# A change to a kernel

A Trainium2 kernel in raw Bass. Each change is traced through the code before it is run; then its result is given, and at the end why.

## The inputs

The reference program's inputs, by name, type and shape:

~~~text
x: float32 [50000, 64]
src: int32 [25000]
dst: int32 [25000]
edge_attr_4: float32 [25000, 4]
edge_type_32: int32 [25000]
node_vec: float32 [50000]
L0_gnn_weight: float32 [32, 64, 64]
L0_gnn_E_per_rel: int32 [32]
L1_gnn_W: float32 [64, 64]
L1_gnn_gamma: float32 [64]
L1_gnn_beta: float32 [64]
L2_gnn_We_k: float32 [64, 1, 64]
L2_gnn_We_b: float32 [1, 64]
L2_gnn_Ws_k: float32 [64, 64]
L2_gnn_Ws_b: float32 [64]
L2_gnn_Wr_k: float32 [64, 1, 64]
L2_gnn_Wr_b: float32 [1, 64]
L2_gnn_Wa_k: float32 [64, 1]
L2_gnn_Wa_b: float32 [1]
L3_gnn_W: float32 [64, 64]
L3_gnn_We: float32 [3, 64]
L3_gnn_be: float32 [64]
L3_gnn_Wpre: float32 [192, 64]
L3_gnn_bpre: float32 [64]
L3_gnn_Wpost: float32 [832, 64]
L3_gnn_bpost: float32 [64]
L3_gnn_Wih: float32 [64, 192]
L3_gnn_bih: float32 [192]
L3_gnn_Whh: float32 [64, 192]
L3_gnn_bhh: float32 [192]
~~~

## The kernel

This version passes the check below. Parts that the changes do not touch are left out, as marked.

~~~python
from contextlib import ExitStack
import concourse.bass as bass
from concourse import mybir
F32 = mybir.dt.float32
BF16 = mybir.dt.bfloat16
I32 = mybir.dt.int32
ALU = mybir.AluOpType
ACT = mybir.ActivationFunctionType
AX = mybir.AxisListType
P = 128
D = 64
EPS = 1e-5
LIMIT = 1e38
FAR = float(1 << 20)
def gnn_kernel(nc, x, src, dst, attr, etype, node_vec, w0, w1, gamma, beta,
               we_k, we_b, ws_k, ws_b, wr_k, wr_b, wa_k, wa_b,
               w3, w3e, b3e, wpre, bpre, wpost, bpost, wih, bih, whh, bhh, out, debug=None):
    N = x.shape[0]
    E = src.shape[0]
    PAIR = 8 * P
    HALF = PAIR // 2
    NPAIR = -(-E // PAIR)
    EP = NPAIR * PAIR
    RQ = EP // 256
    NREL = w0.shape[0]
    assert N % (NPAIR * 80) == 0 and NPAIR % 2 == 1 and NREL == 32 and N % 1000 == 0 and RQ <= P
    UNITS = N // 1000
    HIN = 2 * -(-N // 512)
    HP = HIN // 2
    ROUNDS = (NPAIR - 3) // 2
    with ExitStack() as ctx:
        def sb(name, shape, dt=F32):
            return ctx.enter_context(nc.sbuf_tensor(name, shape, dt))
        def dram(name, shape, dt=F32):
            return nc.dram_tensor(name, shape, dt).ap()
        sems = {}
        def sem(name):
            if name not in sems:
                sems[name] = nc.alloc_semaphore(name=name.replace(" ", "_"))
            return sems[name]
        def stage_over():
            nc.clear_and_free_semaphores(list(sems.values()))
            sems.clear()
# ... lines 44 to 50 stand in the diff
            for i in range(2 * ROUNDS, NPAIR):
# ... lines 52 to 57 stand in the diff
        att_d = dram("att_d", (EP, 4))
        same_prev_d = dram("same_prev_d", (EP,), BF16)
        same_next_d = dram("same_next_d", (EP,), BF16)
        thi_d = dram("thi_d", (EP,), BF16)
        tlo_d = dram("tlo_d", (EP,), BF16)
        lim_d = dram("lim_d", (EP,), BF16)
        rcnt_d = dram("rcnt_d", (EP,))
        amp_d = dram("amp_d", (EP,))
        att_amp_d = dram("att_amp_d", (EP,))
        ew_d = dram("ew_d", (EP,))
        comp_d = dram("comp_d", (4, EP))
        where_d = dram("where_d", (HIN * 256, 1), I32)
        ta = dram("ta", (N + EP, D))
        tb = dram("tb", (N + EP, D))
        def flat(t, p):
            return t.rearrange("(p c) -> p c", p=p)
        def edge_rows(t, i):
            return t[N:N + EP, :].rearrange("(a p c) d -> p a (c d)", p=P, c=8)[:, bass.ds(i, 1), :] \
                .rearrange("p a c -> p (a c)")
        def node_rows(t, i):
            return t[0:N, :].rearrange("(a p c) d -> p a (c d)", a=NPAIR, p=80)[:, bass.ds(i, 1), :] \
                .rearrange("p a c -> p (a c)")
        ident = sb("ident", [P, P])
        ones = sb("ones", [P, P])
        XD = sb("XD", [P, NPAIR * 512])
        HH = sb("HH", [P, NPAIR * 512])
        LI = sb("LI", [P, NPAIR, 3, 8], I32)
        IX = sb("IX", [P, NPAIR * 8], I32)
        LASTF = sb("LASTF", [P, NPAIR * 8])
        RCL = sb("RCL", [P, NPAIR * 8])
# ... lines 88 to 90 left out
        (C_EPS, C_NLIM, C_ATT, C_WEB, C_WAB, C_SGN, C_PRE, C_SPRE, C_POST, C_Z, C_R, C_IN, C_HN,
         C_DZ, C_DR, C_DIN, C_AVG, C_RAVG, C_ONE, C_G0, C_G1, C_G2, C_G3, C_L0, C_L1,
         C_EMPTY, C_TWO, C_C) = range(28)
        def col(n, a=0, b=P):
            return cols[a:b, n:n + 1]
        PS = [ctx.enter_context(nc.psum_tensor(f"ps{n}", [P, 512], F32)) for n in range(8)]
        W0S = sb("W0S", [P, 4, 4, D])
# ... lines 98 to 105 left out
        G = [sb(f"G{k}", [P, 8, D]) for k in range(2)]
        XG = [sb(f"XG{k}", [P, 8, D]) for k in range(2)]
        MG = [sb(f"MG{k}", [P, 8], I32) for k in range(2)]
        ST = [sb(f"ST{k}", [P, 2, 8], I32) for k in range(2)]
# ... lines 110 to 115 left out
        TY = [sb(f"TY{k}", [P, 2, 1024], BF16) for k in range(2)]
# ... lines 117 to 120 left out
        def rows(t):
            return t.rearrange("p (c d) -> p c d", d=D)
# ... lines 123 to 126 left out
        with nc.Block() as block:
            @block.gpsimd
            def _(pool):
# ... lines 130 to 132 left out
                nc.gpsimd.memset(ident[:], 0.0).then_inc(sem("ident zero"), 1)
                nc.gpsimd.memset(ones[:], 1.0)
                pool.wait_ge(sem("ident zero"), 1)
                nc.gpsimd.affine_select(out=ident[:], in_=ident[:], compare_op=ALU.not_equal, fill=1.0,
                                        base=0, pattern=[[-1, P]], channel_multiplier=1)
            @block.sync
            def _(sp):
                s = sem("lists copied")
                sp.dma_start(flat(src_d[0:E], 125), flat(src, 125)).then_inc(s, 16)
                sp.dma_start(flat(dst_d[1:E + 1], 125), flat(dst, 125)).then_inc(s, 16)
# ... lines 143 to 180 left out
        halves = (XD, HH)
# ... lines 182 to 196 left out
        with nc.Block() as block:
# ... lines 198 to 223 left out
            def _(act):
                with act.If(act.value_load(unsorted[0:1, 0:1]) != 0):
                    act.wait_ge(sem("lists loaded"), 64)
                    for h in range(2):
                        for n, t in enumerate((*lists, lists[0])):
                            nc.scalar.activation(mixed[h][:, :, n], t[:, h * P:(h + 1) * P], ACT.Copy).then_inc(sem("interleaved"), 1)
                        nc.scalar.activation(mixed_attrs[h], attrs_of[h], ACT.Copy).then_inc(sem("interleaved"), 1)
                    act.wait_ge(sem("sorted loaded"), 32)
                    for h in range(2):
                        for n, t in enumerate(lists):
                            nc.scalar.activation(t[:, h * P:(h + 1) * P], mixed[h][:, :, n], ACT.Copy).then_inc(sem("separated"), 1)
                        nc.scalar.activation(attrs_of[h], mixed_attrs[h], ACT.Copy).then_inc(sem("separated"), 1)
            @block.vector
            def _(dve):
                with dve.If(dve.value_load(unsorted[0:1, 0:1]) != 0):
# ... lines 239 to 243 left out
                    for h in range(2):
                        with dve.Fori(0, COLS // 2) as c:
                            n = c + h * (COLS // 2)
                            here = halves[h][:, bass.ds(c * P, P)]
                            nc.vector.tensor_tensor(mine, here, ident[:], ALU.mult).then_inc(sem("mine"), 1)
# ... lines 249 to 251 left out
                            nc.vector.scalar_tensor_tensor(out=ties, in0=here, scalar=key, in1=earlier,
                                                           op0=ALU.is_equal, op1=ALU.mult).then_inc(sem("ties"), 1)
# ... lines 254 to 268 left out
            def _(pool):
                with pool.If(pool.value_load(unsorted[0:1, 0:1]) != 0):
# ... lines 271 to 274 left out
                    pool.sem_inc(sem("rank free"), 1)
                    pool.wait_ge(sem("records landed"), 32)
                    for h in range(2):
                        with pool.Fori(0, COLS // 2) as c:
                            n = c + h * (COLS // 2)
                            nc.gpsimd.tensor_copy(record, records[h][:, bass.ds(c, 1), :].rearrange("p a k -> p (a k)")).then_inc(sem("record staged"), 1)
                            pool.wait_ge(sem("record staged"), n + 1)
                            pool.wait_ge(sem("ranked"), n + 1)
                            pool.sem_inc(sem("record turn"), 1)
                            nc.gpsimd.indirect_dma_start(sorted_d, bass.IndirectOffsetOnAxis(ap=rank_i, axis=0), record, None).then_inc(sem("record moved"), 16)
                            pool.wait_ge(sem("record moved"), 16 * n + 16)
                            pool.sem_inc(sem("rank free"), 1)
                    pool.sem_inc(sem("records moved"), 1)
# ... lines 288 to 312 left out
        with nc.Block() as block:
# ... lines 314 to 322 left out
                sp.wait_ge(sem("flags"), 10)
# ... lines 324 to 341 left out
            def _(dve):
                dve.wait_ge(sem("rows loaded"), 96)
                f = sem("flags")
# ... lines 345 to 400 left out
                def turned(n, half):
# ... lines 402 to 431 left out
                pe.wait_ge(sem("flags"), 10)
# ... lines 433 to 498 left out
        HOT_LO = [TY[k][:].rearrange("p a (b l) -> p (a b) l", l=256) for k in range(2)]
# ... lines 500 to 502 left out
        upto, before = words(G[1])[:, 0:P], words(G[1])[0:HP, P:P + HP]
# ... lines 504 to 507 left out
        with nc.Block() as block:
# ... lines 509 to 526 left out
            def _(sp):
# ... lines 528 to 531 left out
                for a in range(2):
                    sp.dma_start(flat(where_d[a * HP * 256:(a + 1) * HP * 256, :].rearrange("n o -> (n o)"), HP),
                                 where_i[:, a * 256:(a + 1) * 256]).then_inc(sem("where written"), 16)
                sp.wait_ge(sem("where written"), 32)
# ... lines 536 to 541 left out
            def _(pe):
                for i in range(NPAIR):
                    pe.wait_ge(sem("hot"), 16 * i + 16)
                    for c in range(8):
                        for a in range(2):
                            ins = nc.tensor.matmul(PS[6 + a][:, 0:HIN], HOT_LO[i % 2][:, c, a * P:(a + 1) * P], hot_hi(i % 2, c),
                                                   start=(i + c == 0), stop=(i == NPAIR - 1 and c == 7))
                    ins.then_inc(sem("counted"), 1)
                pe.wait_ge(sem("orders"), 2)
                pe.wait_ge(sem("histogram"), 2)
                for hf in range(2):
# ... lines 553 to 560 left out
                    nc.tensor.transpose(PS[3][0:HP, o + P:o + 2 * P], high, ident[:]).then_inc(sem("cumulated"), 1)
# ... lines 562 to 569 left out
                nc.tensor.transpose(PS[0][0:D, 192:196], t_e3[:], ident[0:4, 0:4]).then_inc(sem("products"), 1)
# ... lines 571 to 574 left out
                nc.tensor.matmul(PS[1][:, 384:385], t_ws2[:], t_web[:], start=True, stop=True).then_inc(sem("products"), 1)
                pe.wait_ge(sem("factors"), 2)
                nc.tensor.transpose(PS[2][0:D, 0:64], t_w3p[:, 128:192], i64).then_inc(sem("products"), 1)
                pe.wait_ge(sem("factors"), 3)
                nc.tensor.matmul(PS[3][0:D, 0:192], t_ut, t_wih[:], start=True, stop=True).then_inc(sem("products"), 1)
# ... lines 580 to 582 left out
                nc.tensor.matmul(PS[5][:, 0:1], ident[:], t_bias[:, 0:1], start=True, stop=True).then_inc(sem("products"), 1)
# ... lines 584 to 589 left out
            def _(dve):
# ... lines 591 to 599 left out
                for h in range(2):
                    for k in range(4):
                        nc.vector.memset(col(C_G0 + k, h * D, (h + 1) * D), float(2 * k + h)).then_inc(sem("constants"), 1)
                    for m in range(2):
                        nc.vector.memset(col(C_L0 + m, h * D, (h + 1) * D), float(2 * m + h)).then_inc(sem("constants"), 1)
# ... lines 605 to 614 left out
                for i in range(NPAIR):
                    if i >= 2:
                        dve.wait_ge(sem("counted"), i - 1)
                    for c in range(8):
                        n = 8 * i + c
                        nc.vector.tensor_scalar(HOT_LO[i % 2][:, c, :], numbers, lo_f[:, n:n + 1], None, ALU.is_equal).then_inc(sem("hot"), 1)
                        nc.vector.tensor_scalar(hot_hi(i % 2, c), numbers[:, 0:HIN], hi_f[:, n:n + 1], None, ALU.is_equal).then_inc(sem("hot"), 1)
                dve.wait_ge(sem("counted"), NPAIR)
# ... lines 623 to 655 left out
                dve.wait_ge(sem("products"), 1)
# ... lines 657 to 667 left out
                dve.wait_ge(sem("products"), 2)
                nc.vector.tensor_copy(t_w3p, PS[1][0:D, 64:256]).then_inc(f, 1)
                dve.wait_ge(sem("products cleared"), 13)
                for h in range(2):
                    q = slice(h * D, (h + 1) * D)
                    i64 = ident[q, q]
# ... lines 674 to 700 left out
                dve.wait_ge(sem("products"), 3)
                nc.vector.tensor_copy(t_ut, PS[2][0:D, 0:64]).then_inc(f, 1)
                dve.wait_ge(sem("products"), 4)
                nc.vector.tensor_copy(t_gin, PS[3][0:D, 0:192]).then_inc(b, 1)
                dve.wait_ge(sem("products"), 5)
# ... lines 706 to 719 left out
        FL = [sb(f"FL{k}", [P, 512], BF16) for k in range(2)]
        S = sb("S", [P, 512])
        CR = sb("CR", [P, 2])
        MASKED = [[big[2 * h + k // 2][:, (k % 2) * 512:(k % 2 + 1) * 512] for k in range(4)] for h in range(2)]
        CHOSEN = [[big[4 + h][:, m * 512:(m + 1) * 512] for m in range(2)] for h in range(2)]
        def load_flags(sp, t, flags, i, name):
            for h in range(2):
                sp.dma_start(t[h * D:(h + 1) * D, :],
                             flags[bass.ds(i * PAIR + h * HALF, HALF)].rearrange("(o c) -> o c", o=1)
                             .broadcast_to([D, HALF])).then_inc(sem(name), 16)
        def ln_sum(dve, t, k, name, i, bias=False):
            v = t
            if bias:
                nc.vector.tensor_tensor(Y[k][:], t, bcd(CB[:]), ALU.add).then_inc(sem(name + " y"), 1)
                dve.wait_ge(sem(name + " y"), i + 1)
                v = Y[k][:]
            nc.vector.tensor_reduce(SM[k][:, 0, :], v, AX.X, ALU.add).then_inc(sem(name + " sum"), 1)
            dve.wait_ge(sem(name + " sum"), i + 1)
            nc.vector.scalar_tensor_tensor(out=XC[k][:], in0=bc8(SM[k][:, 0, :]), scalar=-1.0 / D, in1=v,
                                           op0=ALU.mult, op1=ALU.add).then_inc(sem(name + " centred"), 1)
        def ln_square(act, k, name, i):
            act.wait_ge(sem(name + " centred"), i + 1)
            nc.scalar.activation(SQ[k][:], XC[k][:], ACT.Square).then_inc(sem(name + " squares"), 1)
        def ln_var(dve, k, name, i):
            dve.wait_ge(sem(name + " squares"), i + 1)
            nc.vector.tensor_reduce(SM[k][:, 1, :], SQ[k][:], AX.X, ALU.add).then_inc(sem(name + " var"), 1)
        def ln_rstd(act, k, name, i):
            act.wait_ge(sem(name + " var"), i + 1)
            nc.scalar.activation(SM[k][:, 2, :], SM[k][:, 1, :], ACT.Ln, scale=1.0 / D, bias=col(C_EPS)).then_inc(sem(name + " log"), 1)
            act.wait_ge(sem(name + " log"), i + 1)
            nc.scalar.activation(SM[k][:, 3, :], SM[k][:, 2, :], ACT.Exp, scale=-0.5).then_inc(sem(name + " rstd"), 1)
        def ln_out(dve, k, name, i, twice=False):
            dve.wait_ge(sem(name + " rstd"), i + 1)
            for c in range(2 if twice else 1):
                nc.vector.scalar_tensor_tensor(out=H[k][:, :, c, :] if twice else H[k][:].rearrange("p a b d -> p (a b d)")[:, 0:512].rearrange("p (c d) -> p c d", d=D),
                                               in0=XC[k][:], scalar=0.0, in1=bc8(SM[k][:, 3, :]),
                                               op0=ALU.max, op1=ALU.mult).then_inc(sem(name + " h"), 1)
        def hrow(k, j):
            return H[k][:].rearrange("p a b d -> p (a b d)")[:, j * P:(j + 1) * P]
        def scan_pair(dve, out, flags, data, carry, name, n):
            for h in range(2):
                q = slice(h * D, (h + 1) * D)
                o = slice((1 - h) * D, (2 - h) * D)
                nc.vector.tensor_tensor_scan(out[q, :], flags[q, :], data[q, :], carry[q, 0:1], ALU.mult, ALU.add).then_inc(sem(name), 1)
                dve.wait_ge(sem(name), n + 2 * h + 1)
                nc.vector.tensor_copy(carry[o, 0:1], out[q, 511:512]).then_inc(sem(name), 1)
                dve.wait_ge(sem(name), n + 2 * h + 2)
        with nc.Block() as block:
# ... lines 768 to 878 stand in the diff
        RU = [big[k][:, 512:1024] for k in range(2)]
        H2 = [big[2 + k][:, 0:512] for k in range(2)]
        def gather_stage(act, i, k, name):
            nc.scalar.activation(ST[k][:, 0, :], IX[:, bass.ds(i * 8, 8)], ACT.Copy).then_inc(sem(name + " staged"), 1)
        def gather(pool, i, k, name, table):
            pool.wait_ge(sem(name + " staged"), i + 1)
            pool.sem_inc(sem(name + " turn"), 1)
            for c in range(8):
                nc.gpsimd.indirect_dma_start(G[k][:, c, :], None, table, bass.IndirectOffsetOnAxis(ap=ST[k][:, 0, c:c + 1], axis=0)).then_inc(sem(f"{name} landed {k}"), 16)
        def turn_rows(pe, k, i, name, out):
            for j in range(4):
                ins = nc.tensor.transpose(out[:, j * P:(j + 1) * P], hrow(k, j), ident[:])
            ins.then_inc(sem(name + " turned"), 1)
        with nc.Block() as block:
            @block.gpsimd
            def _(pool):
                def find(i, k):
                    pool.wait_ge(sem("l1 sources"), i + 1)
                    pool.sem_inc(sem("l1 find turn"), 1)
                    for c in range(8):
                        nc.gpsimd.indirect_dma_start(MG[k][:, c:c + 1], None, where_d, bass.IndirectOffsetOnAxis(ap=ST[k][:, 1, c:c + 1], axis=0)).then_inc(sem(f"l1 found {k}"), 16)
                find(0, 0)
                find(1, 1)
                def body(i, r, k):
                    gather(pool, i, k, "l1", ta)
                    if exists(i + 2):
                        find(i + 2, k)
                rounds(pool, body)
            @block.sync
            def _(sp):
                load_flags(sp, FL[0], same_prev_d, 0, "l1 flags landed 0")
                load_flags(sp, FL[1], same_prev_d, 1, "l1 flags landed 1")
                def body(i, r, k):
                    if exists(i + 2):
                        sp.wait_ge(sem("l1 scanned"), 4 * i + 4)
                        load_flags(sp, FL[k], same_prev_d, i + 2, f"l1 flags landed {k}")
                rounds(sp, body)
            @block.scalar
            def _(act):
                load_log_exp(act)
                def sources(i, k):
                    nc.scalar.activation(ST[k][:, 1, :], LI[:, bass.ds(i, 1), 0, :].rearrange("p a c -> p (a c)"), ACT.Copy).then_inc(sem("l1 sources"), 1)
                def found(i, n, k):
                    act.wait_ge(sem(f"l1 found {k}"), 128 * n + 128)
                    nc.scalar.activation(IX[:, bass.ds(i * 8, 8)], MG[k][:], ACT.Copy).then_inc(sem("l1 found kept"), 1)
                    nc.scalar.activation(ST[k][:, 0, :], MG[k][:], ACT.Copy).then_inc(sem("l1 staged"), 1)
                sources(0, 0)
                sources(1, 1)
                found(0, 0, 0)
                sources(2, 0)
                found(1, 0, 1)
                ln_square(act, 0, "l1", 0)
                ln_rstd(act, 0, "l1", 0)
                def body(i, r, k):
                    if exists(i + 3):
                        sources(i + 3, 1 - k)
                    if exists(i + 2):
                        found(i + 2, r + 1, k)
                    if exists(i + 1):
                        ln_square(act, 1 - k, "l1", i + 1)
                        ln_rstd(act, 1 - k, "l1", i + 1)
                    act.wait_ge(sem("l1 u"), i + 1)
                    nc.scalar.activation(rows(EX[k]), U[k], ACT.Exp).then_inc(sem("l1 exp"), 1)
                    act.wait_ge(sem("l1 elu"), i + 1)
                    nc.scalar.activation(H2[k], HH[:, bass.ds(i * 512, 512)], ACT.Square).then_inc(sem("l1 squared"), 1)
                rounds(act, body)
            @block.tensor
            def _(pe):
                def total(ps, rhs, first, last):
                    return nc.tensor.matmul(ps[:], ones[:], rhs, start=first, stop=last, skip_group_check=True)
                pe.wait_ge(sem("l1 zeros"), 1)
                total(PS[4], H2[0], True, False)
                total(PS[5], H2[0], True, False).then_inc(sem("l1 sums open"), 1)
                def body(i, r, k):
                    pe.wait_ge(sem("l1 h"), i + 1)
                    turn_rows(pe, k, i, "l1", PS[0])
                    pe.wait_ge(sem("l1 scanned"), 4 * i + 4)
                    for j in range(4):
                        ins = nc.tensor.matmul(PS[1][:, j * P:(j + 1) * P], S[:, j * P:(j + 1) * P], bd["w1"][:], start=True, stop=True)
                    ins.then_inc(sem("l1 products"), 1)
                    last = isinstance(i, int) and i == NPAIR - 1
                    pe.wait_ge(sem("l1 elu"), i + 1)
                    total(PS[4], HH[:, bass.ds(i * 512, 512)], False, last)
                    pe.wait_ge(sem("l1 squared"), i + 1)
                    total(PS[5], H2[k], False, last).then_inc(sem("l1 summed"), 1)
                rounds(pe, body)
            @block.vector
            def _(dve):
                nc.vector.memset(CR[:], 0.0).then_inc(sem("l1 carry clear"), 1)
                nc.vector.memset(H2[0], 0.0).then_inc(sem("l1 zeros"), 1)
                dve.wait_ge(sem("l1 landed 0"), 128)
                ln_sum(dve, G[0][:], 0, "l1", 0)
                ln_var(dve, 0, "l1", 0)
                ln_out(dve, 0, "l1", 0)
                dve.wait_ge(sem("l1 sums open"), 1)
                def body(i, r, k):
                    nk, nr = 1 - k, r + k
                    more = exists(i + 1)
                    if more:
                        dve.wait_ge(sem(f"l1 landed {nk}"), 128 * nr + 128)
                        ln_sum(dve, G[nk][:], nk, "l1", i + 1)
                    dve.wait_ge(sem("l1 turned"), i + 1)
                    dve.wait_ge(sem(f"l1 flags landed {k}"), 32 * r + 32)
                    scan_pair(dve, S, FL[k], PS[0], CR, "l1 scanned", 4 * i)
                    if more:
                        ln_var(dve, nk, "l1", i + 1)
                    dve.wait_ge(sem("l1 products"), i + 1)
                    nc.vector.tensor_tensor(U[k], rows(PS[1][:]), bc8(RCL[:, bass.ds(i * 8, 8)]), ALU.mult).then_inc(sem("l1 u"), 1)
                    if more:
                        ln_out(dve, nk, "l1", i + 1)
                    dve.wait_ge(sem("l1 u"), i + 1)
                    nc.vector.tensor_scalar(rows(RU[k]), U[k], 0.0, -1.0, ALU.max, ALU.add).then_inc(sem("l1 relu"), 1)
                    dve.wait_ge(sem("l1 exp"), i + 1)
                    dve.wait_ge(sem("l1 relu"), i + 1)
                    nc.vector.scalar_tensor_tensor(out=HH[:, bass.ds(i * 512, 512)], in0=EX[k], scalar=1.0, in1=RU[k],
                                                   op0=ALU.min, op1=ALU.add).then_inc(sem("l1 elu"), 1)
                rounds(dve, body)
        gb = big[0][:, 0:128]
        bn = big[1][:, 0:64 * 8]
        with nc.Block() as block:
# ... lines 999 to 1010 left out
            def _(pe):
                pe.wait_ge(sem("bn steps"), 9)
                for h in range(2):
                    nc.tensor.matmul(PS[0][h * D:(h + 1) * D, 0:1], CB[0:1, :], ones[0:1, 0:1], start=True, stop=True).then_inc(sem("c turned"), 1)
            @block.vector
            def _(dve):
# ... lines 1017 to 1044 left out
                dve.wait_ge(sem("c turned"), 2)
                nc.vector.tensor_copy(col(C_C), PS[0][:, 0:1])
                dve.wait_ge(q, 9)
        def spread(name, make_z=False):
            stage_over()
            with nc.Block() as block:
                @block.gpsimd
                def _(pool):
                    def body(i, r, k):
                        down = i * -1 + (NPAIR - 1)
                        xd = rows(XD[:, bass.ds(down * 512, 512)])
                        if make_z:
                            nc.gpsimd.tensor_tensor(ZT[:], rows(HH[:, bass.ds(down * 512, 512)]), bcd(AB[:]), ALU.mult).then_inc(sem(name + " ah"), 1)
                            pool.wait_ge(sem(name + " ah"), i + 1)
                            pool.sem_inc(sem(name + " pool turn"), 1)
                            nc.gpsimd.tensor_tensor(xd, xd, ZT[:], ALU.add).then_inc(sem(name + " z"), 1)
                            pool.wait_ge(sem(name + " z"), i + 1)
                        else:
                            pool.wait_ge(sem(name + " y free"), i + 1)
                            pool.sem_inc(sem(name + " pool turn"), 1)
                            nc.gpsimd.tensor_tensor(Y[k][:], xd, bcd(CB[:]), ALU.add).then_inc(sem(name + " y"), 1)
                    if not make_z:
                        pool.sem_inc(sem(name + " y free"), 2)
                    rounds(pool, body)
                @block.sync
                def _(sp):
                    def store(i):
                        down = i * -1 + (NPAIR - 1)
                        sp.wait_ge(sem(name + " z"), i + 1)
                        sp.dma_start(edge_rows(ta, down), XD[:, bass.ds(down * 512, 512)]).then_inc(sem(name + " z written"), 16)
                    load_flags(sp, FL[0], same_next_d, NPAIR - 1, name + " flags landed 0")
                    load_flags(sp, FL[1], same_next_d, NPAIR - 2, name + " flags landed 1")
                    def body(i, r, k):
                        if make_z:
                            store(i)
                        if exists(i + 2):
                            down = i * -1 + (NPAIR - 3)
                            sp.wait_ge(sem(name + " spread"), 4 * i + 4)
                            load_flags(sp, FL[k], same_next_d, down, f"{name} flags landed {k}")
                    rounds(sp, body)
                    if make_z:
                        sp.wait_ge(sem(name + " z written"), 16 * NPAIR)
                @block.scalar
                def _(act):
                    load_log_exp(act)
                    act.sem_inc(sem(name + " kept"), 2)
                    ln_square(act, 0, name, 0)
                    ln_rstd(act, 0, name, 0)
                    def body(i, r, k):
                        down = i * -1 + (NPAIR - 1)
                        if exists(i + 1):
                            ln_square(act, 1 - k, name, i + 1)
                            ln_rstd(act, 1 - k, name, i + 1)
                        act.wait_ge(sem(name + " spread"), 4 * i + 4)
                        nc.scalar.activation(HH[:, bass.ds(down * 512, 512)], big[k][:, 0:512], ACT.Copy).then_inc(sem(name + " kept"), 1)
# ... lines 1100 to 1102 left out
                    def body(i, r, k):
                        pe.wait_ge(sem(name + " h"), i + 1)
                        turn_rows(pe, k, i, name, PS[k])
                    rounds(pe, body)
                @block.vector
                def _(dve):
                    def centre(i, k, at):
                        if make_z:
                            dve.wait_ge(sem(name + " z"), i + 1)
                            ln_sum(dve, rows(XD[:, bass.ds(at, 512)]), k, name, i, bias=True)
                        else:
                            dve.wait_ge(sem(name + " y"), i + 1)
                            ln_sum(dve, Y[k][:], k, name, i)
                            dve.wait_ge(sem(name + " centred"), i + 1)
                            dve.sem_inc(sem(name + " y free"), 1)
# ... lines 1118 to 1127 left out
                    def body(i, r, k):
                        nk = 1 - k
# ... lines 1130 to 1164 left out
        SS = big[7][:].rearrange("p (n c) -> p n c", n=2)
        MSG = XG
        with nc.Block() as block:
# ... lines 1168 to 1171 left out
                def body(i, r, k):
                    if exists(i + 3):
                        gather(pool, i + 3, 1 - k, "l2", ta)
# ... lines 1175 to 1179 left out
                def body(i, r, k):
                    if exists(i + 2):
                        sp.wait_ge(sem("l2 before"), i + 1)
                        load_flags(sp, LIM[k], lim_d, i + 2, f"l2 limits landed {k}")
                    sp.wait_ge(sem("l2 z"), i + 1)
                    sp.dma_start(edge_rows(tb, i), XD[:, bass.ds(i * 512, 512)]).then_inc(sem("l2 rows written"), 16)
# ... lines 1186 to 1232 left out
            def _(pe):
                def products(i, k):
                    pe.wait_ge(sem("l2 h"), i + 1)
                    turn_rows(pe, k, i, "l2", PS[0])
                    hd = HH[:, bass.ds(i * 512, 512)]
                    nc.tensor.matmul(PS[1][:], bd["wr"][:], hd, start=True, stop=False)
                    pe.wait_ge(sem("l2 hs"), i + 1)
                    nc.tensor.matmul(PS[1][:], bd["wews"][:], HS[:], start=False, stop=True)
                    nc.tensor.matmul(PS[2][:], bd["we"][:], HS[:], start=True, stop=True).then_inc(sem("l2 products"), 1)
# ... lines 1242 to 1246 left out
                def body(i, r, k):
                    if exists(i + 1):
                        products(i + 1, 1 - k)
                    pe.wait_ge(sem("l2 summed"), 4 * i + 4)
                    for j in range(4):
                        nc.tensor.transpose(PS[4][:, j * P:(j + 1) * P], SS[:, 0, j * P:(j + 1) * P], ident[:])
                    for j in range(4):
                        ins = nc.tensor.matmul(PS[5][:, 2 * j:2 * j + 2], SS[:, 1, j * P:(j + 1) * P], sel[:], start=True, stop=True)
                    ins.then_inc(sem("l2 back"), 1)
                    if exists(i + 1):
                        logits(i + 1)
                rounds(pe, body)
            @block.vector
            def _(dve):
                def centre(i, n, k):
                    dve.wait_ge(sem(f"l2 landed {k}"), 128 * n + 128)
                    ln_sum(dve, G[k][:], k, "l2", i, bias=True)
# ... lines 1264 to 1334 left out
        FF = TY[0][:, 1, :].bitcast(F32)
        DP = 125
# ... lines 1337 to 1351 left out
        with nc.Block() as block:
# ... lines 1353 to 1361 left out
            def _(sp):
                def load(i, k):
                    sp.dma_start(G[k][0:DP].rearrange("p c d -> p (c d)"), x_u[:, bass.ds(i, 1), :].rearrange("p a c -> p (a c)")).then_inc(sem(f"d landed {k}"), 16)
# ... lines 1365 to 1369 left out
                def body(i, n, j):
                    k = j % 2
                    if unit_exists(i + 4):
                        sp.wait_ge(sem("d y"), i + 3)
                        load(i + 4, k)
                    sp.wait_ge(sem("d o"), i + 1)
                    sp.dma_start(out_u[:, bass.ds(i, 1), :].rearrange("p a c -> p (a c)"), OD[k].rearrange("p c d -> p (c d)")).then_inc(sem(f"d written {k}"), 16)
# ... lines 1377 to 1415 left out
                def body(i, n, j):
                    if unit_exists(i + 3):
                        pool.wait_ge(sem("d o turn"), i + 1)
                        biased(i + 3, n + (j % 2) + 1, (j + 3) % CYCLE)
                    if unit_exists(i + 2):
                        newton(i + 2, j)
# ... lines 1422 to 1437 left out
                def body(i, n, j):
                    k = j % 2
                    act.wait_ge(sem("d n sum"), i + 1)
                    nc.scalar.activation(ND, PS[7][:, 0:DW], ACT.Tanh, bias=col(C_DIN)).then_inc(sem("d n"), 1)
                    if unit_exists(i + 1):
                        ht(i + 1, 1 - k)
                    if unit_exists(i + 2):
                        ln_square(act, k, "d", i + 2)
                    if unit_exists(i + 1):
                        gates(i + 1, 1 - k)
                units(act, body)
            @block.tensor
            def _(pe):
                def start(i, k):
                    pe.wait_ge(sem("d h"), i + 1)
                    for j in range(4):
                        ins = nc.tensor.transpose(PS[1][:, j * DP:(j + 1) * DP], hrow(k, j)[0:DP, :], ident[0:DP, 0:DP])
# ... lines 1455 to 1467 left out
                def body(i, n, j):
# ... lines 1469 to 1472 left out
                    for j in range(4):
                        for t in (ND, FD0):
                            ins = nc.tensor.matmul(PS[0][0:DP, j * P:(j + 1) * P], t[:, j * DP:(j + 1) * DP], ident[:],
# ... lines 1476 to 1481 left out
            def _(dve):
                def centre(i, n, j):
                    k = j % 2
                    dve.wait_ge(sem("d y"), i + 1)
                    nc.vector.tensor_reduce(SM[k][:, 0, :], YD[j], AX.X, ALU.add).then_inc(sem("d sum"), 1)
                    dve.wait_ge(sem("d sum"), i + 1)
                    nc.vector.scalar_tensor_tensor(out=XC[k][:], in0=bc8(SM[k][:, 0, :]), scalar=-1.0 / D, in1=YD[j],
                                                   op0=ALU.mult, op1=ALU.add).then_inc(sem("d centred"), 1)
# ... lines 1490 to 1526 left out
        ZZ = BEFORE
# ... lines 1528 to 1537 left out
        with nc.Block() as block:
# ... lines 1539 to 1654 left out
            def _(pe):
                def dst(i):
# ... lines 1657 to 1666 left out
                def turn(i, k):
                    pe.wait_ge(sem("l3 h"), i + 1)
                    turn_rows(pe, k, i, "l3", PS[0])
# ... lines 1670 to 1681 left out
                def body(i, r, k):
# ... lines 1683 to 1688 left out
                    for h, c in enumerate(both):
                        nc.tensor.matmul(PS[3][:], bd[("mmA", "mmB")[h]][:], MM[:, c], start=False, stop=False)
                        ins = nc.tensor.matmul(PS[3][:], bd[("xxA", "xxB")[h]][:], S2[:, c], start=False, stop=False)
                    ins.then_inc(sem("l3 aggregates used"), 1)
                    for h, c in enumerate(both):
                        pe.wait_ge(sem("l3 scaled"), 2 * i + h + 1)
                        ins = nc.tensor.matmul(PS[3][:], bd[("sumA", "sumB")[h]][:], ZZ[:, c], start=False, stop=(h == 1))
# ... lines 1696 to 1710 left out
                    for j in range(4):
                        ins = nc.tensor.transpose(PS[4][:, j * P:(j + 1) * P], FF[:, j * P:(j + 1) * P], ident[:])
# ... lines 1713 to 1715 left out
            def _(dve):
                def centre(i, n, k):
                    dve.wait_ge(sem(f"l3 landed {k}"), 128 * n + 128)
                    ln_sum(dve, G[k][:], k, "l3", i, bias=True)
# ... lines 1720 to 1818 left out
~~~

## The check

Each version is built for the chip and then run in the instruction-level simulator with its race detector on. The run must end, and the outputs must be finite and agree with the reference within bounds. A version can fail by a data race, a semaphore race, a deadlock, NaN or inf, wrong values, a read of memory that it has not written, or a refusal by the build. The simulator fills memory that was never written with NaN and refuses most reads of bytes that still belong to an earlier tile.

## Change 1, to the kernel above

~~~diff
--- before.py
+++ after.py
@@ -44,7 +44,9 @@
             nc.all_engine_barrier()
         def load_log_exp(act):
             nc.scalar.preload_act_table_set("natural_log_exp_and_others")
-        def rounds(eng, body, first=0):
+        def rounds(eng, body, first=0, peel=0):
+            for i in range(peel):
+                body(i, i // 2, i % 2)
             with eng.Fori(first // 2, ROUNDS) as r:
                 body(2 * r, r, 0)
                 body(2 * r + 1, r, 1)
@@ -52,6 +54,8 @@
                 body(i, i // 2, i % 2)
         def exists(i):
             return not isinstance(i, int) or i < NPAIR
+        def began(i):
+            return not isinstance(i, int) or i >= 0
         src_d = dram("src_d", (EP,), I32)
         dst_d = dram("dst_d", (EP + 2,), I32)
         typ_d = dram("typ_d", (EP,), I32)
@@ -768,111 +772,175 @@
             @block.scalar
             def _(act):
                 load_log_exp(act)
-                def stage(i, k):
-                    nc.scalar.activation(ST[k][:], LI[:, bass.ds(i, 1), 0:2, :].rearrange("p a b c -> p (a b) c"), ACT.Copy).then_inc(sem("l0 staged"), 1)
-                stage(0, 0)
-                stage(1, 1)
-                ln_square(act, 0, "l0", 0)
-                ln_rstd(act, 0, "l0", 0)
-                def body(i, r, k):
-                    if exists(i + 1):
-                        ln_square(act, 1 - k, "l0", i + 1)
-                        ln_rstd(act, 1 - k, "l0", i + 1)
-                    if exists(i + 2):
-                        act.wait_ge(sem("l0 x1"), i + 1)
-                        stage(i + 2, k)
+                def sources(i, k):
+                    nc.scalar.activation(ST[k][:, 0, :], LI[:, bass.ds(i, 1), 0, :].rearrange("p a c -> p (a c)"), ACT.Copy).then_inc(sem("l0 sources"), 1)
+                def targets(i, k):
+                    nc.scalar.activation(ST[k][:, 1, :], LI[:, bass.ds(i, 1), 1, :].rearrange("p a c -> p (a c)"), ACT.Copy).then_inc(sem("l0 targets"), 1)
+                sources(0, 0)
+                sources(1, 1)
+                targets(0, 0)
+                targets(1, 1)
+                act.wait_ge(sem("l0 src landed 0"), 128)
+                sources(2, 0)
+                for i in range(2):
+                    ln_square(act, i, "l0", i)
+                    ln_rstd(act, i, "l0", i)
+                def body(i, r, k):
+                    if exists(i + 3):
+                        act.wait_ge(sem(f"l0 src landed {1 - k}"), 128 * (r + k) + 128)
+                        sources(i + 3, 1 - k)
+                    if exists(i + 2):
+                        ln_square(act, k, "l0", i + 2)
+                        ln_rstd(act, k, "l0", i + 2)
+                        act.wait_ge(sem(f"l0 dst landed {k}"), 128 * r + 128)
+                        targets(i + 2, k)
                 rounds(act, body)
             @block.gpsimd
             def _(pool):
-                def body(i, r, k):
-                    pool.wait_ge(sem("l0 staged"), i + 1)
+                def gather_sources(i, k):
+                    pool.wait_ge(sem("l0 sources"), i + 1)
+                    if not (isinstance(i, int) and i < 2):
+                        pool.wait_ge(sem("l0 centred"), i - 1)
                     pool.sem_inc(sem("l0 turn"), 1)
                     for c in range(8):
                         nc.gpsimd.indirect_dma_start(G[k][:, c, :], None, x, bass.IndirectOffsetOnAxis(ap=ST[k][:, 0, c:c + 1], axis=0)).then_inc(sem(f"l0 src landed {k}"), 16)
+                def gather_targets(i, k):
+                    pool.wait_ge(sem("l0 targets"), i + 1)
+                    if not (isinstance(i, int) and i < 2):
+                        pool.wait_ge(sem("l0 x1"), i - 1)
+                    pool.sem_inc(sem("l0 turn"), 1)
                     for c in range(8):
                         nc.gpsimd.indirect_dma_start(XG[k][:, c, :], None, x, bass.IndirectOffsetOnAxis(ap=ST[k][:, 1, c:c + 1], axis=0)).then_inc(sem(f"l0 dst landed {k}"), 16)
-                rounds(pool, body)
+                for i in range(3):
+                    gather_sources(i, i % 2)
+                def body(i, r, k):
+                    gather_targets(i, k)
+                    if exists(i + 3):
+                        gather_sources(i + 3, 1 - k)
+                rounds(pool, body, first=2, peel=2)
             @block.sync
             def _(sp):
-                def load(i, k):
+                def load_types(i, k):
                     for n, t in enumerate((thi_d, tlo_d)):
                         sp.dma_start(TY[k][:, n, :], t[bass.ds(i * PAIR, PAIR)].rearrange("(o c) -> o c", o=1).broadcast_to([P, PAIR])).then_inc(sem(f"l0 types landed {k}"), 16)
-                    load_flags(sp, FL[k], same_prev_d, i, f"l0 flags landed {k}")
-                load(0, 0)
-                load(1, 1)
+                def store(i):
+                    sp.wait_ge(sem("l0 x1"), i + 1)
+                    sp.dma_start(edge_rows(ta, i), XD[:, bass.ds(i * 512, 512)]).then_inc(sem("l0 rows written"), 16)
+                load_types(0, 0)
+                load_types(1, 1)
+                load_flags(sp, FL[0], same_prev_d, 0, "l0 flags landed 0")
+                load_flags(sp, FL[1], same_prev_d, 1, "l0 flags landed 1")
                 def body(i, r, k):
                     for t in (ta, tb):
                         sp.dma_start(node_rows(t, i), node_rows(x, i)).then_inc(sem("tables filled"), 16)
-                    sp.wait_ge(sem("l0 x1"), i + 1)
-                    sp.dma_start(edge_rows(ta, i), XD[:, bass.ds(i * 512, 512)]).then_inc(sem("l0 rows written"), 16)
-                    if exists(i + 2):
-                        load(i + 2, k)
-                rounds(sp, body)
+                    if began(i - 1):
+                        if exists(i + 1):
+                            sp.wait_ge(sem("l0 scanned"), 4 * i)
+                            load_flags(sp, FL[1 - k], same_prev_d, i + 1, f"l0 flags landed {1 - k}")
+                        store(i - 1)
+                    if exists(i + 2):
+                        sp.wait_ge(sem("l0 chosen"), 4 * i + 4)
+                        load_types(i + 2, k)
+                rounds(sp, body, first=2, peel=2)
+                store(NPAIR - 1)
                 sp.wait_ge(sem("l0 rows written"), 16 * NPAIR)
                 sp.wait_ge(sem("tables filled"), 32 * NPAIR)
             @block.tensor
             def _(pe):
-                def body(i, r, k):
+                def turn(i, k):
                     pe.wait_ge(sem("l0 h"), 2 * i + 2)
                     for h in range(2):
                         for j in range(4):
                             ins = nc.tensor.transpose(PS[h][:, j * P:(j + 1) * P],
                                                       H[k][:, 2 * j + h, :, :].rearrange("p b d -> p (b d)"), ident[:])
                         ins.then_inc(sem("l0 turned"), 1)
-                    for h in range(2):
-                        pe.wait_ge(sem("l0 masked"), 8 * i + 4 * h + 4)
-                        for m in range(2):
-                            for g in range(4):
-                                ins = nc.tensor.matmul(PS[2 + 2 * h + m][:], W0S[:, g, 2 * m:2 * m + 2, :].rearrange("p l o -> p (l o)"),
-                                                       MASKED[h][g], start=(g == 0), stop=(g == 3))
-                        ins.then_inc(sem("l0 products"), 1)
+                def products(i, h):
+                    pe.wait_ge(sem("l0 masked"), 8 * i + 4 * h + 4)
+                    for m in range(2):
+                        for g in range(4):
+                            ins = nc.tensor.matmul(PS[2 + 2 * h + m][:], W0S[:, g, 2 * m:2 * m + 2, :].rearrange("p l o -> p (l o)"),
+                                                   MASKED[h][g], start=(g == 0), stop=(g == 3))
+                    ins.then_inc(sem("l0 products"), 1)
+                def back(i):
+                    pe.wait_ge(sem("l0 scanned"), 4 * i + 4)
+                    for j in range(4):
+                        ins = nc.tensor.transpose(PS[7][:, j * P:(j + 1) * P], S[:, j * P:(j + 1) * P], ident[:])
+                    ins.then_inc(sem("l0 sums back"), 1)
+                turn(0, 0)
+                products(0, 0)
+                def body(i, r, k):
+                    if exists(i + 1):
+                        turn(i + 1, 1 - k)
+                    products(i, 1)
+                    if began(i - 1):
+                        back(i - 1)
+                    if exists(i + 1):
+                        products(i + 1, 0)
                     for h in range(2):
                         pe.wait_ge(sem("l0 chosen"), 4 * i + 2 * h + 2)
                         for m in range(2):
                             ins = nc.tensor.matmul(PS[6][:], bd[("sumA", "sumB")[h]][:], CHOSEN[h][m],
                                                    start=(h + m == 0), stop=(h + m == 2))
                     ins.then_inc(sem("l0 messages"), 1)
-                    pe.wait_ge(sem("l0 scanned"), 4 * i + 4)
-                    for j in range(4):
-                        ins = nc.tensor.transpose(PS[7][:, j * P:(j + 1) * P], S[:, j * P:(j + 1) * P], ident[:])
-                    ins.then_inc(sem("l0 sums back"), 1)
-                rounds(pe, body)
+                rounds(pe, body, first=2, peel=2)
+                back(NPAIR - 1)
             @block.vector
             def _(dve):
+                def centre(i, n, k):
+                    dve.wait_ge(sem(f"l0 src landed {k}"), 128 * n + 128)
+                    ln_sum(dve, G[k][:], k, "l0", i)
+                def masks(i, h, n, k):
+                    if h == 0:
+                        dve.wait_ge(sem(f"l0 types landed {k}"), 32 * n + 32)
+                    dve.wait_ge(sem("l0 turned"), 2 * i + h + 1)
+                    for g in range(4):
+                        nc.vector.scalar_tensor_tensor(out=MASKED[h][g], in0=TY[k][:, 0, h * 512:(h + 1) * 512],
+                                                       scalar=col(C_G0 + g), in1=PS[h][:],
+                                                       op0=ALU.is_equal, op1=ALU.mult).then_inc(sem("l0 masked"), 1)
+                def choose(i, h, k):
+                    dve.wait_ge(sem("l0 products"), 2 * i + h + 1)
+                    for m in range(2):
+                        nc.vector.scalar_tensor_tensor(out=CHOSEN[h][m], in0=TY[k][:, 1, h * 512:(h + 1) * 512],
+                                                       scalar=col(C_L0 + m), in1=PS[2 + 2 * h + m][:],
+                                                       op0=ALU.is_equal, op1=ALU.mult).then_inc(sem("l0 chosen"), 1)
+                def scan(i, n, k):
+                    dve.wait_ge(sem("l0 messages"), i + 1)
+                    dve.wait_ge(sem(f"l0 flags landed {k}"), 32 * n + 32)
+                    scan_pair(dve, S, FL[k], PS[6], CR, "l0 scanned", 4 * i)
+                def add(i, n, k):
+                    dve.wait_ge(sem("l0 sums back"), i + 1)
+                    dve.wait_ge(sem(f"l0 dst landed {k}"), 128 * n + 128)
+                    nc.vector.tensor_tensor(rows(XD[:, bass.ds(i * 512, 512)]), rows(PS[7][:]), XG[k][:], ALU.add).then_inc(sem("l0 x1"), 1)
                 nc.vector.memset(CR[:], 0.0).then_inc(sem("l0 carry clear"), 1)
-                dve.wait_ge(sem("l0 src landed 0"), 128)
-                ln_sum(dve, G[0][:], 0, "l0", 0)
+                centre(0, 0, 0)
                 ln_var(dve, 0, "l0", 0)
                 ln_out(dve, 0, "l0", 0, twice=True)
+                centre(1, 0, 1)
+                masks(0, 0, 0, 0)
+                ln_var(dve, 1, "l0", 1)
+                masks(0, 1, 0, 0)
+                ln_out(dve, 1, "l0", 1, twice=True)
                 def body(i, r, k):
                     nk, nr = 1 - k, r + k
-                    dve.wait_ge(sem(f"l0 types landed {k}"), 32 * r + 32)
-                    for h in range(2):
-                        dve.wait_ge(sem("l0 turned"), 2 * i + h + 1)
-                        for g in range(4):
-                            nc.vector.scalar_tensor_tensor(out=MASKED[h][g], in0=TY[k][:, 0, h * 512:(h + 1) * 512],
-                                                           scalar=col(C_G0 + g), in1=PS[h][:],
-                                                           op0=ALU.is_equal, op1=ALU.mult).then_inc(sem("l0 masked"), 1)
-                    if exists(i + 1):
-                        dve.wait_ge(sem(f"l0 src landed {nk}"), 128 * nr + 128)
-                        ln_sum(dve, G[nk][:], nk, "l0", i + 1)
-                    for h in range(2):
-                        dve.wait_ge(sem("l0 products"), 2 * i + h + 1)
-                        for m in range(2):
-                            nc.vector.scalar_tensor_tensor(out=CHOSEN[h][m], in0=TY[k][:, 1, h * 512:(h + 1) * 512],
-                                                           scalar=col(C_L0 + m), in1=PS[2 + 2 * h + m][:],
-                                                           op0=ALU.is_equal, op1=ALU.mult).then_inc(sem("l0 chosen"), 1)
-                        if h == 0 and exists(i + 1):
-                            ln_var(dve, nk, "l0", i + 1)
-                    if exists(i + 1):
-                        ln_out(dve, nk, "l0", i + 1, twice=True)
-                    dve.wait_ge(sem("l0 messages"), i + 1)
-                    dve.wait_ge(sem(f"l0 flags landed {k}"), 32 * r + 32)
-                    scan_pair(dve, S, FL[k], PS[6], CR, "l0 scanned", 4 * i)
-                    dve.wait_ge(sem("l0 sums back"), i + 1)
-                    dve.wait_ge(sem(f"l0 dst landed {k}"), 128 * r + 128)
-                    nc.vector.tensor_tensor(rows(XD[:, bass.ds(i * 512, 512)]), rows(PS[7][:]), XG[k][:], ALU.add).then_inc(sem("l0 x1"), 1)
-                rounds(dve, body)
+                    if began(i - 1):
+                        scan(i - 1, r - 1 + k, nk)
+                    choose(i, 0, k)
+                    if exists(i + 1):
+                        masks(i + 1, 0, nr, nk)
+                    if exists(i + 2):
+                        centre(i + 2, r + 1, k)
+                    if began(i - 1):
+                        add(i - 1, r - 1 + k, nk)
+                    choose(i, 1, k)
+                    if exists(i + 2):
+                        ln_var(dve, k, "l0", i + 2)
+                    if exists(i + 1):
+                        masks(i + 1, 1, nr, nk)
+                    if exists(i + 2):
+                        ln_out(dve, k, "l0", i + 2, twice=True)
+                rounds(dve, body, first=2, peel=2)
+                scan(NPAIR - 1, (NPAIR - 1) // 2, (NPAIR - 1) % 2)
+                add(NPAIR - 1, (NPAIR - 1) // 2, (NPAIR - 1) % 2)
         stage_over()
         U = [XG[k][:] for k in range(2)]
         EX = [big[k][:, 0:512] for k in range(2)]
~~~

### Trace

1. Hunks in order.
- `rounds` gains `peel`, run as Python ints before `Fori(first // 2, ROUNDS)`. `began(i)` is added.
- Scalar: `stage` splits into `sources` (ST[k][:,0]) and `targets` (ST[k][:,1]), on semaphores "l0 sources" and "l0 targets". Squares and rstd run two pairs ahead.
- Pool: `gather_sources` (G) runs three pairs ahead and `gather_targets` (XG) stays at i.
- Sync: types (TY) and flags (FL) load separately, and the store of XD lags by one.
- Tensor: `turn` (PS0/1), `products` (PS2–5), `back` (PS7) and messages (PS6) are reordered.
- Vector: prologue for pairs 0 and 1. The body mixes scan and add of i-1, choose of i, masks of i+1 and norm of i+2, with an epilogue.

2. Loop coverage. With `first=2, peel=2` the trips are 0, 1, then r = 1..ROUNDS-1 giving 2..NPAIR-4, then NPAIR-3..NPAIR-1. Every pair runs once. Act uses default `rounds` and covers the same set. In the loop, the largest i+3 is NPAIR-1, within LI. The smallest i-1 there is 1, so `bass.ds((i-1)*512, 512)` stays inside XD. Both Boolean helpers return True for expressions, correctly.

3. ST source slot. Can `sources(i+3, 1-k)` overwrite indices still being read? It follows `wait_ge(src landed {1-k}, 128*(r+k)+128)`. For i=0 that is slot 1 at 128, pair 1. For i=1 it is slot 0 at 256, pair 2. For i=4 (r=2) it is slot 1 at 384, pair 5. Each names pair i+1, the previous user of that slot. The prologue's `sources(2, 0)` follows pair 0's 128.

4. G and its semaphore. `gather_sources(i)` waits "l0 centred" >= i-1, so centre(i-2) has read G[k]. Pair 2 needs 1 and pair 3 needs 2. Could increments of pair i+3 help meet a wait meant for i+1? The gather also needs "l0 sources" >= i+4, after Act's wait, and centred >= i+2, after the vector wait. Thresholds therefore stay separate. Eight DMAs at 16 give the full 128, and only full counts are tested, which is the completion rule the Trainium skill's DMA page states.

5. XG and the target slot. `targets(i+2, k)` follows "dst landed k" >= 128*r+128, which is pair i. `gather_targets(i+2)` then needs targets >= i+3 and x1 >= i+1, so add(i) has read XG[k]. Pair 2 requires x1 >= 1. Both waiters pass before new increments can start. Source and target indices occupy disjoint columns of ST.

6. Norm scratch, now two ahead. centre(i+2) rewrites XC[k]. Its reader ln_square(i) was awaited by ln_var(i), and its reader ln_out(i) was awaited by turn(i), whose "turned" count masks(i,0) awaited before centre(i+2). SM[k][:,3] is rewritten by Act only after var >= i+3, and ln_var(i+2) stands behind ln_out(i). SQ[k] is rewritten after centred(i+2), behind ln_var(i). Within centre, the sum is awaited before its use.

7. H. ln_out(i+2) writes H[k] in body i. turn(i) is complete because masks(i,1) awaited "turned" >= 2i+2 one body earlier. The prologue writes H[0] and H[1] for the first time. turn(i+1) waits 2i+4, both halves of ln_out(i+1).

8. PS0 and PS1. Does turn(i+1) overwrite a bank still read by masks(i,*)? Vector body i-1 has masks(i,1) before ln_out(i+1). The prologue has masks(0,1) before ln_out(1). The h wait closes both banks.

9. PS2–5 and MASKED. products(i+1,0) waits masked >= 8i+12, issued after choose(i,0), so PS2 and PS3 are free. products(i,1) waits 8i+8, from masks(i,1), which follows choose(i-1,1), so PS4 and PS5 are free. masks(i+1,0) rewrites MASKED[0] after products >= 2i+1. masks(i+1,1) rewrites MASKED[1] after 2i+2. Increment order is (0,0)=1, (0,1)=2, (1,0)=3, matching the thresholds.

10. CHOSEN and PS6. The message matmuls of i wait 4i+2, raised by choose(i,0), which stands behind scan(i-1), the last reader of PS6. scan(i) waits messages >= i+1 before choose(i+1,0) rewrites CHOSEN. The single group runs start at h+m=0 and stop at h+m=2. No other group opens in bank 6.

11. S and PS7. back(i-1) waits scanned >= 4i. add(i-2) is in body i-1, ahead of scan(i-1), so PS7 has been read. scan(i) rewrites S in body i+1, after add(i-1) awaited "sums back" >= i. Body 0 skips the scan, and `back` is likewise skipped.

12. Flags and types. Scan's n for pair i-1 is r-1+k: i=1 gives 0, i=2 gives 0, i=3 gives 1. FL[1-k] is reloaded for i+1 after scanned >= 4i, when scan(i-1) is over. Flags 0 and 1 are preloaded and flags 2 load at i=1. TY[k] reloads after chosen >= 4i+4, and masks(i,1) is earlier still on the vector queue. Each landing adds 32, and masks(i+1) uses nr=r+k. choose needs no new type wait because masks of the same pair already took it.

13. Cycle question, first trips. Pool issues sources 0 and 1, and source 2 needs centre(0). centre(0) needs only landing 0. PE turn(0) gets h=2, masks(0,0) follows, then products(0,0). turn(1) needs ln_out(1), which needs masks(0,1) and rstd(1), both free to proceed. Vector body 0 needs products 1 and 2, types 1 and source 2, all available. Act body 0 then obtains var(2) and dst 0, and Pool obtains source 4 at its body 1.

14. Middle trip i. Vector's scan(i-1) needs messages(i-1), at the end of PE body i-1. masks(i+1,0) needs turn(i+1), first in PE body i. products(i,1) needs only masks of body i-1. centre(i+2) needs Pool body i-1, whose index comes from the start of Act body i-1, which follows var(i) and dst(i-2). add(i-1) needs back(i-1), which PE reaches before products(i+1,0). Sync's chosen wait in body i feeds masks(i+2,0) in body i+1. All edges point backwards in time.

15. End. At NPAIR-1 PE does products(.,1), back(NPAIR-2), messages, then `back(NPAIR-1)`. The vector engine scans with n=(NPAIR-1)//2, slot 0, then adds. Sync stores 0..NPAIR-2 in bodies 1 onward plus the last, giving 16*NPAIR. Tables give 32*NPAIR. Nothing is left pending.

16. Removed waits. Act's x1 wait guarded ST and is replaced by the landing waits. Sync's wait before `load` is replaced by scanned and chosen. "l0 staged" has no remaining reader. "l0 carry clear" is never awaited, but CR is first read after several later vector results are awaited on that FIFO.

17. Legality. The ST copies have the shapes used in the l1 stage, 8 int32 per partition. Operands of masks, choose, scan and add are unchanged. The definitions of XC, SQ and H are left out, so aliases among them cannot be tested. Subtraction on a loop expression, as in `i - 1`, is the one form of arithmetic new to the printed lines, and no printed line counts against it.

18. Weighing. No fault was found. The riskiest new access is PE's turn(i+1) into PS0/PS1 beside masks(i,*), closed by `pe.wait_ge(sem("l0 h"), 2 * i + 2)` with ln_out placed after masks(.,1). The forecast is a pass, with the remaining doubt on unseen buffers and expression handling.

Verdict before the run: it passes the check (chance of passing: 88 in 100).

### Result

The version passed the check. It also gave the right result on a Trainium2 chip.

## Why change 1 passed

A near version failed with a data race:

~~~text
RaceCondition: Single-core race (core 0)
WRITE(big4) without proper synchronization with prior op READ(big4) which is PE instruction #491, but this WRITE is only synchronized with PE instructions through #490.
Prior Instruction I-2544 :  PE Matmult wait:S[l0_chosen]>=2 out=[dt.float32@ps6_set:[[512, 128], [1, 512]]] in=[dt.float32@big4_set:[[1024, 128], [1, 512]], dt.float32@bd_sumA_set:[[128, 128], [1, 128]]] start_tensor_calc=True stop_tensor_calc=False tile_size=(128, 128) tile_position=(0, 0) 
[cut]
~~~

From that version to this one:

~~~diff
--- before.py
+++ after.py
@@ -923,7 +923,7 @@
                 def body(i, r, k):
                     nk, nr = 1 - k, r + k
-                    choose(i, 0, k)
                     if began(i - 1):
                         scan(i - 1, r - 1 + k, nk)
+                    choose(i, 0, k)
                     if exists(i + 1):
                         masks(i + 1, 0, nr, nk)
~~~

The tight place is the reuse of `CHOSEN[0]`, which lies in `big[4]`. In the tensor body the order is `products(i + 1, 0)`, then the message matmuls of pair i that read `CHOSEN`. `choose(i + 1, 0)` waits only for "l0 products" >= 2i+3. `products(i + 1, 0)` raises that count before those matmuls run, so this wait does not protect the buffer.

The protection is the scan placed ahead of it. `scan(i - 1, r - 1 + k, nk)` executes `dve.wait_ge(sem("l0 messages"), i + 1)` with its own argument i-1, and "l0 messages" rises on the last message matmul. Only then does `choose(i, 0, k)` write. TensorE matmuls complete in program order, as the Trainium skill states, so that one increment covers all the matmuls before it.

The near version puts `choose(i, 0, k)` first. At i = 1 its wait is products >= 3, which reaches PE #490, likely the end of `products(1, 0)`. The message's reader, #491, waits "l0_chosen">=2, reads big4 with `bd_sumA` and opens the ps6 group: the first message matmul of pair 0. The unordered write is likely `choose(1, 0)`; the message does not print the writing instruction. The rule, that a rewrite needs proper synchronization with the prior read, is the checker's and, as the message puts it, was missing here for this WRITE and PE instruction #491.

The trace in hindsight. The forecast was right. Step 10 decided it: it orders `choose(i+1,0)` behind "messages >= i+1" through the scan, exactly the order the near version loses. Step 18 named PS0/PS1 as the riskiest access instead. That access is closed as stated, but the near run shows the order of scan and choose to be the fragile one.

The recounted thresholds 2i+4, 8i+12, 8i+8, 4i+2 and 384 for pair 5 all hold.

Step 17 left open aliases among `XC`, `SQ` and `H`, whose definitions are left out, and subtraction on a loop expression. The pass settles that the build accepts the subtraction and that the simulator saw no such conflict. The right result on the chip agrees.

To carry over. When a software-pipelined change moves the next pair's matmuls ahead of the current pair's readers on TensorE, check that each rewrite of those readers' buffer follows a wait that covers the readers, such as one on their own semaphore or on a later matmul's, since the products count now rises before they run.
